# A change to a kernel

A Trainium2 kernel in raw Bass. Each change is traced through the code before it is run; then its result is given, and at the end why.

## The inputs

From the reference program:

~~~python
kernel_name = 'mk_macaron_d2_jaxref_r8_340bd6'
~~~

The reference program's inputs, by name, type and shape:

~~~text
L0_attn_x: float32 [2, 512, 256]
L0_attn_W_in: float32 [1024, 256]
L0_attn_conv_w: float32 [512, 4]
L0_attn_conv_b: float32 [512]
L0_attn_W_x: float32 [160, 512]
L0_attn_W_dt: float32 [512, 128]
L0_attn_b_dt: float32 [512]
L0_attn_A_log: float32 [512, 16]
L0_attn_Dp: float32 [512]
L0_attn_W_out: float32 [256, 512]
L0_ffn_W1: float32 [1024, 256]
L0_ffn_W2: float32 [256, 1024]
L0_ffn_W3: float32 [1024, 256]
L1_attn_Wq: float32 [256, 256]
L1_attn_bq: float32 [256]
L1_attn_Wk: float32 [256, 256]
L1_attn_bk: float32 [256]
L1_attn_Wv: float32 [256, 256]
L1_attn_bv: float32 [256]
L1_attn_Wo: float32 [256, 256]
L1_attn_bo: float32 [256]
L1_ffn_gate_w: float32 [8, 256]
L1_ffn_w1: float32 [8, 256, 176]
L1_ffn_w2: float32 [8, 176, 256]
L1_ffn_w3: float32 [8, 256, 176]
L1_ffn_sw1: float32 [256, 176]
L1_ffn_sw2: float32 [176, 256]
L1_ffn_sw3: float32 [256, 176]
~~~

## The kernel

This version passes the check below. Parts that the changes do not touch are left out, as marked.

~~~python
import concourse.bass as bass
from concourse import mybir
from contextlib import ExitStack
import numpy as np
F32 = mybir.dt.float32
BF16 = mybir.dt.bfloat16
F32R = mybir.dt.float32r
ALU = mybir.AluOpType
ACT = mybir.ActivationFunctionType
AX = mybir.AxisListType
P = 128
NB, T, D = 2, 512, 256
# ... lines 13 to 15 left out
DI, DS, DTR, DCONV = 512, 16, 128, 4
EC = DI // P
# ... lines 18 to 32 left out
SOFTPLUS_DVE, SOFTPLUS_POOL = (0, 1), (2, 3)
MAX_BANKS = (0, 7)
# ... lines 35 to 44 stand in the diff
P_SLOTS = 5
RING = 2
# ... lines 47 to 53 left out
FFN0, MAMBA, FFN1, MOE0, ATTN, MOE1 = range(6)
# ... lines 55 to 58 left out
WORK_AT = ATTN_W_AT + 7 * DC * D
# ... lines 60 to 64 left out
KEY, QUERY, VALUE = range(3)
HEAD_PARTS = ((KEY, 0), (QUERY, 0), (KEY, 1), (QUERY, 1), (VALUE, 0), (VALUE, 1))
# ... lines 67 to 79 stand in the diff
            return t
    return -1 if n < EARLY else STEPS
def up_start(i):
    return 4 * i if i < 2 else 6 * i - 4
def down_start(i):
    return 6 * i + 12 if i < UNITS - 2 else 6 * UNITS - 4 + 2 * (i - UNITS + 2)
def up_end(i):
    return up_start(i) + 3
def down_end(i):
    return down_start(i) + 1
def turn(stage, b):
    return {(ATTN, 0): 8, (MOE1, 0): 9, (ATTN, 1): 10, (MOE1, 1): 11}.get((stage, b), 2 * stage + b)
# ... lines 92 to 96 left out
def build(nc, x, W_in, conv_w, conv_b, W_x, W_dt, b_dt, A_log, Dp, W_out, W1, W2, W3, Wq, bq, Wk, bk,
          Wv, bv, Wo, bo, gate_w, w1, w2, w3, sw1, sw2, sw3, const_f, const_b, aux_q, aux_k, out):
    ctx = ExitStack()
    with ctx:
# ... lines 101 to 119 left out
        with nc.sbuf_tensor("shared", [P, SHARED], F32) as shared:
# ... lines 121 to 134 left out
        def bank(i, n=1):
            return PS[:, i * 512:(i + n) * 512]
        def cut(region, at, n, dt=F32):
# ... lines 138 to 158 left out
        WdtT, a = cut(shared, a, DI)
        WoutT, a = cut(shared, a, EC * D)
        WxbT = sigT[:, 0:EC * 96]
# ... lines 162 to 181 left out
        for name, n in (("W3", 2048), ("Win", 2048), ("Wx", 512), ("Wxb", 512), ("Wdt", 512),
                        ("Wout", 1024), ("Wq", 512), ("Wk", 512), ("Wv", 512), ("Wo", 512),
                        ("gate", 256), ("vec", 128)):
# ... lines 185 to 189 left out
        xc, a = cut(shared, WORK_AT, EC * T)
        zs, a = cut(shared, a, EC * T)
        delta, a = cut(shared, a, EC * T)
        dx, a = cut(shared, a, EC * T)
# ... lines 194 to 198 left out
        homes = [[t[:, c * T:(c + 1) * T] for c in range(EC)] for t in (xc, delta)]
        xc_of = (homes[0], homes[0][0:2] + homes[1][0:2])
        delta_of = (homes[1], homes[0][2:4] + homes[1][2:4])
        dtT, bc_rest = hc[:, 4 * T:5 * T], hst[:, 0:T]
        c_rows = hc[0:2 * DS, 5 * T:6 * T]
        def softplus_buffers(b, c):
            if c in SOFTPLUS_DVE:
                return hc[:, 2 * c * T:(2 * c + 1) * T], hc[:, (2 * c + 1) * T:(2 * c + 2) * T]
            i = SOFTPLUS_POOL.index(c)
# ... lines 208 to 255 left out
        S = {}
        S[FFN0] = S[FFN1] = stage_sems(FFN0, ("up", "silu", "prod", "high", "hid", "used"))
        for st in (MOE0, MOE1):
            S[st] = stage_sems(st, ("up", "silu", "prod", "high", "hid", "used", "score", "sig", "sigt",
                                    "comb", "combt", "combT", "cb", "mixed"))
        S[MAMBA] = stage_sems(MAMBA, ("xp", "z", "ini", "tap", "xc", "zs", "dt", "dtT", "bc", "part", "left", "dl", "abs",
# ... lines 262 to 268 left out
        def tap_at(b, c, tap):
            return b * len(ALL_TAPS) + (TAPS[b].index((c, tap)) + 1)
        S[ATTN] = stage_sems(ATTN, ("qkv", "ev", "cast", "rest", "vt", "vtok", "wroteq0", "wroteq1", "wrotek0",
                                    "wrotek1", "stacked0", "stacked1", "stacked2", "stacked3", "s1", "max",
                                    "mparts", "mt", "mrows", "mwrote0", "mwrote1", "mstacked0", "mstacked1",
                                    "s2", "p", "v4", "av", "o4", "ot", "otok", "oT_up", "oT", "rc", "vz", "bo"))
# ... lines 275 to 314 left out
        class TensorProgram:
# ... lines 316 to 411 left out
            def side_up(self, b, i, r):
                pe, f = self.pe, F
                it = 2 * SIDE_STAGE[b] + SIDE_BATCH[b]
                h, pair = divmod(i, 4)
                m = 2 * pair + r % 2
                if r == 0:
                    pe.wait_ge(xnT_ev, 2 * it + 2)
                    pe.wait_ge(f["lin"], b * UNITS + i)
# ... lines 420 to 428 left out
            def side_down(self, b, i, r):
                pe, f = self.pe, F
                h, pair = divmod(i, 4)
                m = 2 * pair + r
                if pair == 0 and r == 0:
                    if h:
# ... lines 435 to 442 stand in the diff
                for tc in range(2):
                    t = slice(r * 2 * P + tc * P, r * 2 * P + (tc + 1) * P)
# ... lines 445 to 449 left out
            def side_piece(self, b, n):
                for i in range(UNITS):
                    if up_start(i) <= n <= up_end(i):
                        return self.side_up(b, i, n - up_start(i))
                    if down_start(i) <= n <= down_end(i):
                        return self.side_down(b, i, n - down_start(i))
            def ffn(self, st, b):
                pe, s, it = self.pe, S[st], 2 * st + b
                r, preparing = int(st == FFN1), st == FFN0
# ... lines 459 to 466 stand in the diff
                        self.input_product(bank(m % 2), W1T, m * P, P, FH, b)
                        if preparing:
# ... lines 469 to 584 left out
            def mamba_input(self, b, c):
                pe, s = self.pe, S[MAMBA]
                pe.wait_ge(xnT_ev, 2 * (2 * MAMBA + b) + 2)
                if c == EC - 1:
                    if b:
                        pe.wait_ge(s["mul"], HEAD + 2 * STEPS)
                    else:
                        pe.wait_ge(resid_done, HEAD + 1)
                self.input_product(bank(XP_BANKS[b][c]), WinT, c * P, P, 2 * DI, b).then_inc(s["xp"], 1)
            def mamba_gate(self, b, c):
                self.input_product(bank(Z_BANKS[b][c]), WinT, (EC + c) * P, P, 2 * DI, b)\
                    .then_inc(S[MAMBA]["z"], 1)
            def mamba_output(self, c):
                for tc in range(TC):
                    last = nc.tensor.matmul(bank(MAMBA_OUT[tc // 2])[:, (tc % 2) * D:(tc % 2 + 1) * D],
                                            zs[:, c * T + tc * P:c * T + (tc + 1) * P],
                                            WoutT[:, c * D:(c + 1) * D], start=False,
                                            stop=(c == EC - 1 and tc % 2 == 1))
                return last
            def mamba_last_outputs(self, b):
                for c in (2, 3):
                    self.pe.wait_ge(S[MAMBA]["yf"], b * 2 + c - 1)
                    last = self.mamba_output(c)
                last.then_inc(down_done, 1)
            def mamba(self, b):
                pe, s, it = self.pe, S[MAMBA], 2 * MAMBA + b
                base = b * STEPS
                def project(o, w, width, k):
                    return nc.tensor.matmul(o[0:width, :], w[:, k * width:(k + 1) * width],
                                            xc_of[b][k], start=(k == 0), stop=(k == EC - 1))
# ... lines 615 to 620 stand in the diff
                    for n in range(4):
# ... lines 622 to 656 stand in the diff
                    nc.tensor.matmul(bank(B_BANK), pick[0:96, n:n + 1].broadcast_to([96, P]),
                                     bc_stack[0:96, :], start=True, stop=True).then_inc(s["B"], 1)
                def add_state(t):
                    pe.wait_ge(s["hc"], HEAD + base + t + 1)
                    for j in range(2):
                        last = nc.tensor.matmul(bank(SUM_BANKS[j]), ident[:, :],
                                                hc[:, (t % H_SLOTS * 2 + j) * T:(t % H_SLOTS * 2 + j + 1) * T],
                                                start=False, stop=(t % DS == DS - 1))
                    last.then_inc(s["ys"], 1)
# ... lines 666 to 670 left out
                pe.wait_ge(s["dx"], 2 * b + 1)
# ... lines 672 to 674 left out
                for t in range(STEPS):
                    if t + 1 < STEPS:
                        broadcast_b(t + 1)
                    if t == DS + 2:
                        pe.wait_ge(s["yr"], b * 4 + 2)
                        open_sums()
                    if t >= 2:
# ... lines 682 to 693 stand in the diff
                        self.mamba_input(1, t - STEPS + 2)
                def pieces(first, end):
                    for n in range(first, end):
# ... lines 697 to 723 stand in the diff
                    with pe.Fori(first, end) as g:
                        for qc in range(TC):
                            n = (qc + 1) * P
                            pe.wait_ge(s["max"], HEAD + b * 32 + g * 4 + qc - 3)
                            if qc == 2 and first == 0:
# ... lines 729 to 754 left out
                def scores(hq, j, first=False):
                    pe.wait_ge(s["p"], HEAD + b * NH + hq * 4 + (j - 1))
                    if j == 0:
                        if first:
                            pe.wait_ge(s["max"], HEAD + ((b + 1) * 32 - 2))
                        for half in range(1 if first else HALVES):
# ... lines 761 to 789 left out
                def group(hq, first=False, final=False):
                    scores(hq, 1)
                    scores(hq, 2)
                    if not first:
# ... lines 794 to 799 left out
                scores(0, 0, first=True)
                maxima_to_rows(1)
                group(0, first=True)
# ... lines 803 to 817 left out
        class ScalarProgram:
            def __init__(self, act):
                self.act = act
            def prepare(self):
                act = self.act
                nc.scalar.preload_act_table(ACT.Sqrt)
                self.norm_sd(1)
                for n, (_, _, dst) in enumerate(PREP_FIRST):
                    act.wait_ge(prep_tr, n + 1)
                    o, src = evacuation(bank(n % 4), dst)
                    nc.scalar.activation(o, src, ACT.Copy).then_inc(prep_ev, 1)
                self.norm_evacuate(1, 0)
            def prepare_w2(self):
                act = self.act
                for g in range(FM // 2):
                    act.wait_ge(w2_up, g + 1)
                    nc.scalar.activation(w2_raw2[:, g * 512:(g + 1) * 512], side_bank(g), ACT.Copy)\
                        .then_inc(w2_ev, 1)
                for g in range(FM // 2):
                    act.wait_ge(had_up, g + 1)
                    nc.scalar.activation(W2T[0][:, g * 512:(g + 1) * 512], side_bank(g), ACT.Copy).then_inc(had_hi, 1)
            def prepare_rest(self, m, i):
                for n in rest_groups(m, i):
                    self.act.wait_ge(prep_tr, len(PREP_FIRST) + n + 1)
                    o, src = evacuation(side_bank(n), PREP_REST[n][2])
                    nc.scalar.activation(o, src, ACT.Copy).then_inc(prep_ev, 1)
# ... lines 844 to 851 left out
            def norm_evacuate(self, k, target, chunks=range(DC), banks=(7, 7)):
                for ch in chunks:
                    self.act.wait_ge(xnT_tr, 2 * (k - 1) + ch + 1)
                    nc.scalar.activation(xnT_hi[:, bass.ds(target * DC * T + ch * T, T)], bank(banks[ch]), ACT.Copy)\
                        .then_inc(xnT_high, 1)
            def norm_sd(self, k, loaded=False):
                if not loaded:
# ... lines 859 to 865 stand in the diff
                    last = nc.scalar.activation(xn_tok[:, tc * D:(tc + 1) * D],
# ... lines 867 to 872 stand in the diff
                    x_ = xn_tok[:, tc * D:(tc + 1) * D]
                    last = nc.scalar.activation(x_, x_, ACT.Copy, scale=stats[:, 40 + tc:41 + tc])
                last.then_inc(xn_done, 1)
            def gate(self, s, b, count, p, rows=P):
                act, slot = self.act, p % 2
                act.wait_ge(s["up"], b * count + p + 1)
                act.wait_ge(s["hid"], HEAD + b * count + max(p - 1, 0))
                nc.scalar.activation(gated[0:rows, slot * T:(slot + 1) * T], bank(slot)[0:rows, :], ACT.Silu)\
                    .then_inc(s["silu"], 1)
            def high(self, s, b, count, p, rows=P):
# ... lines 883 to 885 left out
                nc.scalar.activation(ring[p % RING][0][0:rows, :], gated[0:rows, slot * T:(slot + 1) * T], ACT.Copy)\
                    .then_inc(s["high"], 1)
            def side_silu(self, b, i):
                act, f = self.act, F
                act.wait_ge(f["up"], b * UNITS + i + 1)
                if i >= 2:
                    act.wait_ge(*side_done(b, i - 2, "hid"))
                nc.scalar.activation(gated[:, (i % 2) * T:(i % 2 + 1) * T], bank(SIDE_GATE), ACT.Silu)
                if i >= 2:
                    act.wait_ge(*side_used(b, i - 2))
                nc.scalar.activation(side_lin[i % RING], bank(SIDE_LIN), ACT.Copy).then_inc(f["lin"], 1)
            def side_high(self, b, i):
                act, f = self.act, F
                act.wait_ge(*side_done(b, i, "prod"))
                nc.scalar.activation(ring[i % RING][0], gated[:, (i % 2) * T:(i % 2 + 1) * T], ACT.Copy)\
                    .then_inc(f["high"], 1)
            def ffn(self, st, b):
                act, s, it = self.act, S[st], 2 * st + b
# ... lines 904 to 912 stand in the diff
                        self.norm_sd(it + 2)
                        nc.scalar.preload_act_table(ACT.Silu)
                    if preparing:
                        self.prepare_rest(p, 0)
                    if p < FM:
                        self.gate(s, r, FM, p)
# ... lines 919 to 929 left out
            def head_evacuate(self, b, i, at):
# ... lines 931 to 936 left out
                elif kind == QUERY:
# ... lines 938 to 943 left out
            def head_values(self, b, c, at):
                act, s = self.act, S[ATTN]
                act.wait_ge(s["vt"], b * DC + c + 1)
                nc.scalar.activation(v_tok.rearrange("p (t d) -> p t d", t=TC)[:, :, c * P:(c + 1) * P],
                                     bank(at).rearrange("p (t d) -> p t d", t=TC), ACT.Copy).then_inc(s["vtok"], 1)
            def head_cast(self, b, c, part):
                act, s = self.act, S[ATTN]
                name = ("hi", "mid", "lo")[part]
                for x, src, parts in (("k", k32, k_parts), ("q", q32, q_parts)):
# ... lines 953 to 956 left out
                    nc.scalar.activation(part_of(parts, c, part), src[:, c * T:(c + 1) * T], ACT.Copy)\
# ... lines 958 to 971 left out
            def early_head(self):
                nc.scalar.preload_act_table(ACT.Sqrt)
# ... lines 974 to 981 left out
            def moe(self, st, b):
# ... lines 983 to 991 left out
                nc.scalar.preload_act_table(ACT.Exp)
                act.wait_ge(s["score"], b + 1)
                nc.scalar.activation(sigT[0:NE, :], bank(7)[0:NE, :], ACT.Exp, scale=-1.0).then_inc(s["sig"], 1)
                nc.scalar.preload_act_table(ACT.Silu)
                self.gate(s, b, MM, 0, rows(0))
                if early:
                    self.head_values(1, 0, 4)
                self.gate(s, b, MM, 1, rows(1))
# ... lines 1000 to 1002 left out
                for p in range(2, MM + 1):
                    if p == MM // 2 and (st, b) == (MOE0, 0):
                        self.norm_sd(it + 2)
                        nc.scalar.preload_act_table(ACT.Silu)
                    if p == 4 and late:
                        self.norm_sd(2 * ATTN + 1)
                        nc.scalar.preload_act_table(ACT.Silu)
                    if p < MM:
                        self.gate(s, b, MM, p)
                    if p == 3:
                        act.wait_ge(s["combt"], b + 1)
                        nc.scalar.activation(combT[0:3 * NE, :], bank(7)[0:3 * NE, :].bitcast(BF16)[:, 0:T],
                                             ACT.Copy).then_inc(s["combT"], 1)
# ... lines 1016 to 1022 left out
            def mamba_input(self, b, c):
                act, s = self.act, S[MAMBA]
                act.wait_ge(s["xp"], b * EC + c + 1)
                if b:
                    act.wait_ge(s["yf0"], 1)
                nc.scalar.activation(xc_of[b][c], bank(XP_BANKS[b][c]), ACT.Identity,
                                     bias=c_convb[:, c:c + 1],
                                     scale=c_convw[:, c * DCONV + 3:c * DCONV + 4]).then_inc(s["ini"], 1)
            def mamba_silu(self, b, c):
                act, s = self.act, S[MAMBA]
                act.wait_ge(s["tap"], tap_at(b, c, 0))
                x_ = xc_of[b][c]
                nc.scalar.activation(x_, x_, ACT.Silu).then_inc(s["xc"], 1)
            def mamba(self, b):
                act, s, it = self.act, S[MAMBA], 2 * MAMBA + b
                base = b * STEPS
                def chunk(t, c):
                    return t[:, c * T:(c + 1) * T]
                if b == 0:
                    act.wait_ge(prep_ev, len(PREP_FIRST) + len(PREP_REST))
                    act.wait_ge(col_ready, 1)
# ... lines 1044 to 1073 stand in the diff
                    if c in SOFTPLUS_POOL:
                        nc.scalar.activation(softplus_buffers(b, c)[0], o, ACT.Relu, bias=c_bdt[:, c:c + 1])
# ... lines 1076 to 1079 left out
                def logarithm(c):
                    act.wait_ge(s["abs"], b * EC + c + 1)
                    nc.scalar.activation(delta_of[b][c], delta_of[b][c], ACT.Exp, scale=-1.0).then_inc(s["e"], 1)
                    act.wait_ge(s["e"], b * EC + c + 1)
                    nc.scalar.activation(chunk(dx, c), delta_of[b][c], ACT.Ln, bias=1.0).then_inc(s["ln"], 1)
                def rounded(c):
                    i = SOFTPLUS_POOL.index(c)
                    low = softplus_buffers(b, c)[1]
                    act.wait_ge(s["sp"], (b * 2 + i) * 3)
                    nc.scalar.activation(low, delta_of[b][c], ACT.Identity, bias=1.0).then_inc(s["u"], 1)
                    act.wait_ge(s["u"], b * 4 + (2 * i + 1))
                    nc.scalar.activation(low, low, ACT.Identity, bias=minus_one).then_inc(s["u"], 1)
                def part(i, rows, src):
                    nc.scalar.activation(bc_stack[0:rows, :], src[0:rows, :], ACT.Copy).then_inc(s["part"], 1)
                absolute(0)
                logarithm(0)
                absolute(1)
                logarithm(1)
                act.wait_ge(s["bc"], b + 1)
                part(0, 96, bank(BC_BANK[b]))
                nc.scalar.activation(c_rows, bank(BC_BANK[b])[0:2 * DS, :], ACT.Copy).then_inc(s["crows"], 1)
                act.wait_ge(s["left"], 2 * b + 1)
                part(1, 64, bc_rest)
                absolute(2)
# ... lines 1104 to 1109 stand in the diff
                    for j in range(2):
                        c = 2 * half + j
                        if base + t >= D_SLOTS:
                            act.wait_ge(s["scan"], HEAD + 2 * (base + t - D_SLOTS) + j + 1)
                        if n == 0:
# ... lines 1115 to 1157 stand in the diff
                for half in range(HALVES):
                    act.wait_ge(s["mt"], b * HALVES + half + 1)
                    nc.scalar.activation(m_rows[0:3 * HH * TC, half * P:(half + 1) * P],
                                         bank(MAX_BANKS[half]).bitcast(BF16)[0:3 * HH * TC, 0:P], ACT.Copy)\
# ... lines 1162 to 1168 left out
                def group(hq, final=False):
# ... lines 1170 to 1177 left out
                    nc.scalar.activation(o_four, bank(6), ACT.Copy).then_inc(s["o4"], 1)
# ... lines 1179 to 1184 left out
                for c in range(DC):
                    act.wait_ge(s["oT_up"], b * DC + c + 1)
                    nc.scalar.activation(oT[c], bank(c), ACT.Copy).then_inc(s["oT"], 1)
        class VectorProgram:
# ... lines 1189 to 1245 left out
            def norm(self, b, k, free=None):
                self.norm_statistics(b)
                self.norm_scale(b, k, free)
            def norm_statistics(self, b):
# ... lines 1250 to 1265 left out
            def norm_scale(self, b, k, free=None):
                dve, rows = self.dve, self.rows_of_x(b)
                dve.wait_ge(sd_ready, k)
                self.link(nc.vector.reciprocal(stats[:, 40:44], stats[:, 36:40]))
                dve.wait_ge(xnT_tr, 2 * (k - 1))
                if free:
                    dve.wait_ge(*free)
                for tc in range(TC):
                    last = nc.vector.tensor_scalar(xn_tok[:, tc * D:(tc + 1) * D], rows[tc],
                                                   stats[:, 24 + 2 * tc:25 + 2 * tc], stats[:, 40 + tc:41 + tc],
                                                   ALU.subtract, ALU.mult)
                last.then_inc(xn_done, 1)
# ... lines 1278 to 1291 left out
            def times_gate(self, s, b, count, p, rows=P):
                slot = p % 2
                g = gated[0:rows, slot * T:(slot + 1) * T]
                self.dve.wait_ge(s["silu"], b * count + p + 1)
# ... lines 1296 to 1302 left out
            def side_prod(self, b, i):
                g = gated[:, (i % 2) * T:(i % 2 + 1) * T]
                self.dve.wait_ge(F["lin"], b * UNITS + i + 1)
                nc.vector.tensor_tensor(g, g, side_lin[i % RING], ALU.mult).then_inc(F["prod_late"], 1)
            def side_low(self, b, i):
                self.dve.wait_ge(F["high"], b * UNITS + i + 1)
                hi, lo = ring[i % RING]
                nc.vector.tensor_tensor(lo, gated[:, (i % 2) * T:(i % 2 + 1) * T], hi, ALU.subtract)\
                    .then_inc(F["hid_late"], 1)
            def side_residual(self, b, h):
                dve, f = self.dve, F
                it = 2 * SIDE_STAGE[b] + SIDE_BATCH[b]
                dve.wait_ge(*((f["down"], b + 1) if h == 0 else (down_done, it + 1)))
                at = (SIDE_BATCH[b] * TC + 2 * h) * D
                r = x_tok[:, at:at + 2 * D]
                nc.vector.scalar_tensor_tensor(r, bank(SIDE_OUT), 0.5, r, ALU.mult, ALU.add)\
                    .then_inc(f["res"] if h == 0 else resid_done, 1)
                if h:
                    dve.wait_ge(resid_done, HEAD + it + 1)
            def ffn(self, st, b):
# ... lines 1323 to 1331 stand in the diff
                            self.dve.wait_ge(ld["x1"], 16)
                        self.norm(1 - b, it + 2)
# ... lines 1334 to 1337 left out
                    if st == FFN1 and p == 0:
                        self.side_residual(1, 1)
# ... lines 1340 to 1437 left out
            def taps(self, b, chunks):
                dve, s = self.dve, S[MAMBA]
                for c, tap in TAPS[b]:
                    if c in chunks:
                        lag = DCONV - 1 - tap
                        if tap == DCONV - 2:
                            dve.wait_ge(s["ini"], b * EC + c + 1)
                        else:
                            dve.wait_ge(s["tap"], tap_at(b, c, tap + 1))
                        o = xc_of[b][c][:, lag:T]
                        nc.vector.scalar_tensor_tensor(o, bank(XP_BANKS[b][c])[:, 0:T - lag],
                                                       c_convw[:, c * DCONV + tap:c * DCONV + tap + 1],
                                                       o, ALU.mult, ALU.add).then_inc(s["tap"], 1)
            def mamba(self, b):
                dve, v, s, it = self.dve, nc.vector, S[MAMBA], 2 * MAMBA + b
                base = b * STEPS
# ... lines 1454 to 1462 left out
                def softplus(c, between):
                    dve.wait_ge(s["abs"], b * EC + c + 1)
                    pos, low = softplus_buffers(b, c)
                    v.tensor_scalar(pos, bank(DELTA_BANKS[b][c]), c_bdt[:, c:c + 1], 0.0, ALU.add, ALU.max)
# ... lines 1467 to 1473 left out
                    add_softplus(v, b, c, 3).then_inc(s["dx"], 1)
                softplus(0, lambda: None)
                dve.wait_ge(s["crows"], b + 1)
                left(0, 64, bank(BC_BANK[b]))
# ... lines 1478 to 1483 stand in the diff
                    for j in range(2):
                        c = 2 * half + j
                        dve.wait_ge(s["scan"], HEAD + 2 * (base + t - 1) + j + 1)
                        if t % DS == 0:
                            dve.wait_ge(s[("dx", "dx_p")[half]], b * 2 + j + 1)
                        v.tensor_tensor(products[:, j * T:(j + 1) * T], dx[:, c * T:(c + 1) * T], bank(B_BANK),
# ... lines 1490 to 1498 left out
                def add_skip(half):
                    dve.wait_ge(s["ys"], HEAD + base + (half + 1) * DS)
                    for j in range(2):
                        x_ = xc_of[b][2 * half + j]
                        v.scalar_tensor_tensor(x_, x_, c_D[:, 2 * half + j:2 * half + j + 1],
# ... lines 1504 to 1516 stand in the diff
                    times_b(t)
# ... lines 1518 to 1537 stand in the diff
                def maxima(first, end):
                    with dve.Fori(first, end) as g:
# ... lines 1540 to 1573 left out
                for hq in range(NH // 4):
# ... lines 1575 to 1577 left out
                    if b == 0 and hq == 1:
                        self.norm_statistics(1)
                if b == 0:
                    self.norm_scale(1, it + 2)
# ... lines 1582 to 1595 left out
        for name, rows, width, dst in (("W1", FH, D, W1T), ("W3", FH, D, W3T), ("Win", 2 * DI, D, WinT),
                                       ("Wx", DTR, DI, WxdT), ("Wdt", DI, DTR, WdtT), ("Wout", D, DI, WoutT),
# ... lines 1598 to 1604 left out
        PREP_DST["Wxb"] = [(P, WxbT.rearrange("p (k i c) -> p k i c", k=EC, i=3), "three", None)]
        PREP.append(("gate", [[(k * NE, NE, raw["gate"][0:NE, k * P:(k + 1) * P]) for k in range(DC)]]))
        PREP_DST["gate"] = [(P, gateT[:, 0:DC * NE], DC * NE, gateT[:, DC * NE:])]
        PREP.append(("vec", [[(0, VEC_ROWS, raw["vec"][0:VEC_ROWS, :])]]))
        PREP_DST["vec"] = [(P, cols[:, 16:16 + VEC_ROWS], VEC_ROWS, None)]
        PREP_LOAD = {n: n for n in ("W1", "W3", "Win", "Wdt", "Wout", "gate", "vec")}
# ... lines 1611 to 1613 left out
        def evacuation(src, dst):
# ... lines 1615 to 1617 left out
            elif kind:
# ... lines 1619 to 1631 left out
        def _(sp):
# ... lines 1633 to 1652 left out
            def state_rows(b):
                s = S[MAMBA]
# ... lines 1655 to 1657 left out
                for t in range(STEPS):
                    sp.wait_ge(s["hc"], HEAD + b * STEPS + t - 1)
# ... lines 1660 to 1664 left out
            sp.wait_ge(down_done, 2 * MAMBA + 2)
# ... lines 1666 to 1722 left out
        def _(pool):
            def side_low(b, i):
                f = F
                pool.wait_ge(f["high"], b * UNITS + i + 1)
                hi, lo = ring[i % RING]
                nc.gpsimd.tensor_tensor(lo, gated[:, (i % 2) * T:(i % 2 + 1) * T], hi, ALU.subtract)\
                    .then_inc(f["hid"], 1)
            def side_prod(b, i):
                g = gated[:, (i % 2) * T:(i % 2 + 1) * T]
                pool.wait_ge(F["lin"], b * UNITS + i + 1)
                nc.gpsimd.tensor_tensor(g, g, side_lin[i % RING], ALU.mult).then_inc(F["prod"], 1)
            def mamba(b):
                s = S[MAMBA]
                base = b * STEPS
                if b == 0:
                    for i in range(2):
                        side_prod(0, i)
                        side_low(0, i)
                pool.wait_ge(s["dx"], (b + 1) * 2)
                pool.wait_ge(s["cst"], (b + 1) * 16)
                def softplus(i, step):
                    c = SOFTPLUS_POOL[i]
                    if step == 0:
                        pool.wait_ge(s["u"], b * 4 + (2 * i + 2))
                    else:
                        pool.wait_ge(s["sp"], (b * 2 + i) * 3 + step)
                    if step == 2:
                        pool.wait_ge(s["ln"], b * EC + c + 1)
                    add_softplus(nc.gpsimd, b, c, step).then_inc(s["sp"] if step < 3 else s["dx_p"], 1)
                for t in range(STEPS):
# ... lines 1753 to 1756 left out
                    nc.gpsimd.tensor_tensor(
                        hc[:, u * 2 * T:(u + 1) * 2 * T].rearrange("p (c t) -> p c t", c=2),
# ... lines 1759 to 1784 stand in the diff
                for src, hi, lo in pieces:
# ... lines 1786 to 1791 left out
                for src, hi, lo in pieces:
# ... lines 1793 to 1831 left out
        def _(act):
            act.dma_start(cb[:, :], const_b).then_inc(ld["const"], 16)
            act.dma_start(raw["gate"][0:NE, :], gate_w).then_inc(ld["gate"], 16)
# ... lines 1835 to 1947 left out
~~~

## The check

Each version is built for the chip and then run in the instruction-level simulator with its race detector on. The run must end, and the outputs must be finite and agree with the reference within bounds. A version can fail by a data race, a semaphore race, a deadlock, NaN or inf, wrong values, a read of memory that it has not written, or a refusal by the build. The simulator fills memory that was never written with NaN and refuses most reads of bytes that still belong to an earlier tile. The race detector takes semaphore waits and drains, with what follows from them, as order. Queue order serves between TensorE's matmuls and transposes, except in the row-tile case below; on another engine it does not order a compute instruction's write after an earlier compute instruction's read, whatever the distance. It also counts as data races, when nothing orders them, two engines on one PSUM bank and 32-partition quadrant, reads included; two matmuls from different row tiles of one tiling mode into one bank and quadrant; and two Pool instructions in which different Q7 cores both read or both write the same 16 partitions, the cores being counted from each operand's start partition. A wait on an engine's compute instruction covers its earlier compute instructions. Most reads of SBUF or PSUM bytes last written under another tensor's name are refused, padding included.

## Change 1, to the kernel above

~~~diff
--- before.py
+++ after.py
@@ -35,10 +35,12 @@
 B_BANK = 0
 PRODUCT_BANK = 2
 SUM_BANKS = (4, 5)
-SOFTPLUS_AT = (2, 4, 6, 8, 10, 11, 12, 13)
+SOFTPLUS_AT = ((2, 4, 6, 8, 10, 11, 12, 13), (1, 2, 3, 4, 6, 7, 8, 9))
 MAMBA_OUT = (2, 3)
-XP_BANKS, Z_BANKS, DELTA_BANKS = ((4, 5, 0, 2), (7, 1, 6, 0)), ((3, 4, 5, 0), (7, 1, 6, 7)), ((0, 3, 4, 5), (0, 1, 4, 5))
-DT_BANK, BC_BANK = (6, 7), (2, 6)
+XP_BANKS, Z_BANKS, DELTA_BANKS = ((4, 5, 0, 2), (7, 1, 6, 0)), ((3, 4, 0, 6), (6,) * 4), ((6, 5, 3, 4), (0, 6, 4, 5))
+DT_BANK, BC_BANK = (6, 7), (2, 1)
+GATE_AT = (0, 4, 8, 10)
+GATE_OUT = {3: (0,), 7: (1,), 9: (2,), 11: (3,)}
 SIDE_GATE, SIDE_LIN, SIDE_OUT = 7, 1, 6
 STEPS = 2 * DS
 D_SLOTS, H_SLOTS = 3, 3
@@ -67,13 +69,14 @@
 LATE_BANKS, EARLY_BANKS = (7,) * 6, (1, 3, 4, 7, 1, 3)
 UNITS = 8
 PIECES = 6 * UNITS
-LEAD, EARLY, LOOPED = 8, 14, 32
-SIDE_START = 10
+LEAD, EARLY, LOOPED = 8, 10, 40
+SIDE_START = 7
 ON_VECTOR = 6
 def pieces_at(b, t):
     if b == 0:
-        return range(min(EARLY + 3 * max(t - 1, 0) // 2, PIECES), min(EARLY + 3 * t // 2, PIECES))
-    return range(min(3 * max(t - SIDE_START, 0) // 2, LOOPED), min(3 * max(t + 1 - SIDE_START, 0) // 2, LOOPED))
+        first, end = (min(EARLY + 2 * n, EARLY + 4 + 3 * (n - 1) // 2, PIECES) for n in (t, t + 1))
+        return range(first, end)
+    return range(min(8 * max(t - SIDE_START, 0) // 5, LOOPED), min(8 * max(t + 1 - SIDE_START, 0) // 5, LOOPED))
 def step_of(b, n):
     for t in range(STEPS):
         if n in pieces_at(b, t):
@@ -435,8 +438,10 @@
                         pe.wait_ge(f["res"], b + 1)
                     elif b:
                         pe.wait_ge(resid_done, HEAD + 2)
+                        pe.wait_ge(S[MAMBA]["zs"], 6 + EC)
                     else:
                         pe.wait_ge(resid_done, HEAD + 1)
+                        pe.wait_ge(S[MAMBA]["zs"], EC)
                     nc.tensor.matmul(bank(SIDE_OUT), ident_b[:, :], zero_b[:, :], start=True, stop=False)
                 pe.wait_ge(*side_done(b, i, "hid"))
                 hi, lo = ring[i % RING]
@@ -459,8 +464,6 @@
                 pe.wait_ge(xnT_ev, 2 * it + 2)
                 for m in range(FM + 2):
                     if st == FFN1 and m == 1:
-                        for n in (PIECES - 2, PIECES - 1):
-                            self.side_piece(1, n)
                         pe.wait_ge(resid_done, HEAD + it)
                     if m < FM:
                         pe.wait_ge(s["prod"], HEAD + r * FM + max(m - 1, 0))
@@ -615,6 +618,12 @@
                 def step_input(k):
                     pe.wait_ge(s["xc"], b * EC + k + 1)
                     return project(bank(DT_BANK[b]), WxdT, DTR, k)
+                def row_input(k):
+                    pe.wait_ge(s["xc"], b * EC + k + 1)
+                    return project(bank(BC_BANK[b]), WxbT, 96, k)
+                def step_output(c):
+                    nc.tensor.matmul(bank(DELTA_BANKS[b][c]), WdtT[:, c * P:(c + 1) * P], dtT, start=True, stop=True)\
+                        .then_inc(s["dl"], 1)
                 if b == 0:
                     pe.wait_ge(prep_ev, len(PREP_FIRST) + len(PREP_REST))
                     pe.wait_ge(prep_low, len(PREP_FIRST) + REST_LOWS[-1])
@@ -622,35 +631,53 @@
                         self.side_piece(0, n)
                     for ch in range(DC):
                         self.norm_transpose(it + 1, ch, at=2 + ch)
-                    for n in range(4, LEAD):
+                    for n in range(4, LEAD - 2):
                         self.side_piece(0, n)
-                    for c in range(EC):
-                        self.mamba_input(0, c)
-                for c in range(EC):
-                    if b == 0:
-                        if c:
-                            pe.wait_ge(s["tap"], tap_at(b, c - 1, 0))
-                        self.mamba_gate(0, c)
-                        if c:
-                            step_input(c - 1)
-                    elif c:
-                        step_input(c - 1)
-                step_input(EC - 1).then_inc(s["dt"], 1)
-                if b == 0:
-                    pe.wait_ge(s["zs"], EC)
-                pe.wait_ge(s["dtT"], b + 1)
-                for c in range(EC):
-                    if c == 2:
-                        for k in range(EC):
-                            last = project(bank(BC_BANK[b]), WxbT, 96, k)
-                        last.then_inc(s["bc"], 1)
-                        if b:
-                            self.mamba_last_outputs(0)
-                    nc.tensor.matmul(bank(DELTA_BANKS[b][c]), WdtT[:, c * P:(c + 1) * P], dtT, start=True, stop=True)\
-                        .then_inc(s["dl"], 1)
-                if b == 0:
+                    self.mamba_input(0, 0)
+                    self.mamba_input(0, 1)
+                    for n in range(LEAD - 2, LEAD):
+                        self.side_piece(0, n)
+                    self.mamba_input(0, 2)
+                    self.mamba_input(0, 3)
+                    step_input(0)
+                    self.mamba_gate(0, 0)
+                    step_input(1)
+                    self.mamba_gate(0, 1)
+                    step_input(2)
+                    step_input(3).then_inc(s["dt"], 1)
+                    row_input(0)
+                    pe.wait_ge(s["dtT"], 1)
+                    step_output(0)
+                    step_output(1)
+                    for k in range(1, EC):
+                        last = row_input(k)
+                    last.then_inc(s["bc"], 1)
+                    pe.wait_ge(s["zs"], 2)
+                    step_output(2)
+                    step_output(3)
+                    self.mamba_gate(0, 2)
                     for n in range(LEAD, EARLY):
                         self.side_piece(0, n)
+                    pe.wait_ge(s["dx"], 1)
+                    self.mamba_gate(0, 3)
+                    pe.wait_ge(s["zs"], 3)
+                else:
+                    step_input(0)
+                    step_input(1)
+                    row_input(0)
+                    row_input(1)
+                    self.mamba_output(0)
+                    step_input(2)
+                    step_input(3).then_inc(s["dt"], 1)
+                    row_input(2)
+                    row_input(3).then_inc(s["bc"], 1)
+                    pe.wait_ge(s["dtT"], 2)
+                    step_output(0)
+                    step_output(1)
+                    self.mamba_output(1)
+                    self.mamba_last_outputs(0)
+                    step_output(2)
+                    step_output(3)
                 def broadcast_b(t):
                     pe.wait_ge(s["mul"], HEAD + 2 * (base + t))
                     n = t % DS
@@ -682,12 +709,11 @@
                         add_state(t - 2)
                     for n in pieces_at(b, t):
                         self.side_piece(b, n)
-                    if b == 1 and t < EC:
-                        if t == EC - 1:
-                            pe.wait_ge(s["zs"], EC + 1)
-                        self.mamba_gate(1, t)
-                    if t == (27, 6)[b]:
-                        pe.wait_ge(s["zs"], (b + 1) * EC)
+                    if b == 1 and t in GATE_AT:
+                        c = GATE_AT.index(t)
+                        pe.wait_ge(s["zs"], 6 + c)
+                        self.mamba_gate(1, c)
+                    if t == (27, 4)[b]:
                         for ch in range(DC):
                             self.norm_transpose(it + 2, ch, at=(SIDE_GATE, SIDE_LIN)[ch])
                     if b == 0 and t >= STEPS - 2:
@@ -697,27 +723,23 @@
                         self.side_piece(1, n)
                 if b == 0:
                     self.mamba_input(1, 2)
+                    self.mamba_input(1, 3)
                 pe.wait_ge(s["scan"], HEAD + 2 * (base + STEPS))
                 for j in range(2):
                     nc.tensor.matmul(bank(MAMBA_OUT[j]), ident_b[:, :], zero_b[:, :], start=True, stop=False)
                 pe.wait_ge(s["yf0"], b + 1)
-                if b == 0:
-                    add_state(STEPS - 2)
-                    self.mamba_input(1, 3)
-                    add_state(STEPS - 1)
+                if b == 1:
                     self.mamba_output(0)
+                add_state(STEPS - 2)
+                add_state(STEPS - 1)
+                if b == 1:
                     self.mamba_output(1)
-                else:
-                    self.mamba_output(0)
-                    add_state(STEPS - 2)
-                    add_state(STEPS - 1)
-                    self.mamba_output(1)
-                    pieces(LOOPED, LOOPED + 1)
+                    pieces(LOOPED, PIECES - 6)
                     self.mamba_last_outputs(1)
-                    pieces(LOOPED + 1, PIECES - 4)
+                    pieces(PIECES - 6, PIECES - 2)
                     for ch in range(DC):
                         self.norm_transpose(it + 3, ch, at=4 + ch)
-                    pieces(PIECES - 4, PIECES - 2)
+                    pieces(PIECES - 2, PIECES)
             def attention(self, b):
                 pe, s, it = self.pe, S[ATTN], 2 * ATTN + b
                 def scores_by_query(first, end, quad, before):
@@ -859,7 +881,7 @@
                     nc.scalar.preload_act_table(ACT.Sqrt)
                 self.act.wait_ge(var_ready, k)
                 nc.scalar.activation(stats[:, 36:40], stats[:, 32:36], ACT.Sqrt).then_inc(sd_ready, 1)
-            def norm_scale(self, k, b):
+            def norm_centre(self, k, b):
                 act = self.act
                 act.wait_ge(xnT_tr, 2 * (k - 1))
                 for tc in range(TC):
@@ -867,6 +889,8 @@
                                                 x_tok[:, (b * TC + tc) * D:(b * TC + tc + 1) * D], ACT.Identity,
                                                 bias=stats[:, 48 + tc:49 + tc])
                 last.then_inc(centred, 1)
+            def norm_scale(self, k):
+                act = self.act
                 act.wait_ge(centred, k - 3)
                 act.wait_ge(rstd_ready, k - 3)
                 for tc in range(TC):
@@ -904,9 +928,7 @@
                 r, preparing = int(st == FFN1), st == FFN0
                 nc.scalar.preload_act_table(ACT.Silu)
                 if st == FFN1:
-                    self.side_silu(1, UNITS - 1)
                     self.norm_evacuate(it + 1, 1, banks=(4, 5))
-                    self.side_high(1, UNITS - 1)
                 self.gate(s, r, FM, 0)
                 for p in range(1, FM + 1):
                     if p == FM // 2:
@@ -1044,30 +1066,35 @@
                     self.norm_sd(it + 1)
                 nc.scalar.preload_act_table(ACT.Silu)
                 def gate(c):
-                    act.wait_ge(s["z"], b * EC + c + 1)
+                    act.wait_ge(s["z"], c + 1)
                     nc.scalar.activation(chunk(zs, c), bank(Z_BANKS[b][c]), ACT.Silu).then_inc(s["zs"], 1)
                 if b == 0:
                     self.side_silu(0, 0)
                     self.norm_evacuate(it + 1, 0, banks=(2, 3))
                     self.side_high(0, 0)
+                    self.mamba_input(0, 0)
+                    self.mamba_input(0, 1)
                     self.side_silu(0, 1)
-                    for c in range(3):
-                        self.mamba_input(0, c)
-                    self.side_high(0, 1)
+                    self.mamba_input(0, 2)
                     self.mamba_silu(0, 0)
                     self.mamba_input(0, 3)
-                    for c in range(1, EC):
-                        gate(c - 1)
-                        self.mamba_silu(0, c)
-                    gate(EC - 1)
+                    self.mamba_silu(0, 1)
+                    self.side_high(0, 1)
+                    gate(0)
+                    self.mamba_silu(0, 2)
+                    gate(1)
+                    self.mamba_silu(0, 3)
                 else:
                     for c in range(EC):
                         self.mamba_input(1, c)
                     for c in range(EC):
                         self.mamba_silu(1, c)
+                nc.scalar.preload_act_table_set("natural_log_exp_and_others")
                 act.wait_ge(s["dt"], b + 1)
                 nc.scalar.activation(dtT, bank(DT_BANK[b]), ACT.Copy).then_inc(s["dtT"], 1)
-                nc.scalar.preload_act_table_set("natural_log_exp_and_others")
+                def raw_gate(c):
+                    act.wait_ge(s["z"], b * EC + c + 1)
+                    nc.scalar.activation(chunk(zs, c), bank(Z_BANKS[b][c]), ACT.Copy).then_inc(s["zs"], 1)
                 def absolute(c):
                     o = bank(DELTA_BANKS[b][c])
                     act.wait_ge(s["dl"], b * EC + c + 1)
@@ -1104,6 +1131,9 @@
                 act.wait_ge(s["left"], 2 * b + 2)
                 part(2, 32, bc_rest)
                 absolute(3)
+                if b == 0:
+                    raw_gate(2)
+                    raw_gate(3)
                 act.wait_ge(a_ready, 2)
                 def step(t):
                     half, n = divmod(t, DS)
@@ -1115,43 +1145,45 @@
                             act.wait_ge(s[("dx", "dx_p")[half]], b * 2 + j + 1)
                         nc.scalar.activation(decay[t % D_SLOTS][:, j * T:(j + 1) * T], delta_of[b][c], ACT.Exp,
                                              scale=c_A[:, n + c * DS:n + c * DS + 1]).then_inc(s["dA"], 1)
-                def silu(i):
+                def silu(i, gates):
                     nc.scalar.preload_act_table(ACT.Silu)
                     self.side_silu(b, i)
+                    if gates:
+                        act.wait_ge(s["zs"], (EC, 6 + EC)[b])
+                    for c in gates:
+                        nc.scalar.activation(chunk(zs, c), chunk(zs, c), ACT.Silu).then_inc(s["zs"], 1)
                     nc.scalar.preload_act_table_set("natural_log_exp_and_others")
                 for t in range(STEPS):
                     step(t)
                     for i in range(2 * (1 - b), UNITS):
-                        if step_of(b, up_end(i)) + 5 == t:
+                        if step_of(b, up_end(i)) + 4 == t:
                             self.side_high(b, i)
-                        if (1 if b == 0 and i == 2 else step_of(b, up_end(i)) + 3) == t:
+                        if step_of(b, up_end(i)) + 3 == t:
                             if b == 1 and i == 0:
                                 act.wait_ge(s["sp"], 4 * 3 - 1)
-                            silu(i)
-                    if t in (2, 8):
-                        logarithm(2 + t // 8)
-                        rounded(2 + t // 8)
-                    if t == (27, 4)[b]:
+                            silu(i, {(0, 2): (2, 3), (1, 0): (0, 1), (1, 1): (2, 3)}.get((b, i), ()))
+                    if t in ((2, 8), (1, 5))[b]:
+                        logarithm(2 + t // 5)
+                        rounded(2 + t // 5)
+                    if b == 1:
+                        for c in GATE_OUT.get(t, ()):
+                            raw_gate(c)
+                    if t == (27, 2)[b]:
                         nc.scalar.preload_act_table(ACT.Sqrt)
                         self.norm_sd(it + 2, loaded=True)
-                        self.norm_scale(it + 2, 1 - b)
-                        if b:
-                            nc.scalar.preload_act_table(ACT.Silu)
-                            for c in range(EC):
-                                gate(c)
                         nc.scalar.preload_act_table_set("natural_log_exp_and_others")
-                    if t == (30, 9)[b]:
+                        self.norm_centre(it + 2, 1 - b)
+                    if t == (27, 3)[b]:
+                        self.norm_scale(it + 2)
+                    if t == (30, 6)[b]:
                         self.norm_evacuate(it + 2, 1 - b, banks=(SIDE_GATE, SIDE_LIN))
                 if b == 1:
                     nc.scalar.preload_act_table(ACT.Silu)
-                    for i in range(UNITS - 2):
-                        if step_of(b, up_end(i)) + 3 >= STEPS:
-                            self.side_silu(b, i)
-                        if step_of(b, up_end(i)) + 5 >= STEPS:
-                            self.side_high(b, i)
                     self.side_silu(b, UNITS - 2)
+                    self.side_high(b, UNITS - 2)
+                    self.side_silu(b, UNITS - 1)
                     self.norm_sd(it + 3)
-                    self.side_high(b, UNITS - 2)
+                    self.side_high(b, UNITS - 1)
             def attention(self, b):
                 act, s, it = self.act, S[ATTN], 2 * ATTN + b
                 nc.scalar.preload_act_table(ACT.Exp)
@@ -1323,9 +1355,7 @@
                 s, it = S[st], 2 * st + b
                 r, preparing = int(st == FFN1), st == FFN0
                 if st == FFN1:
-                    self.side_prod(1, UNITS - 1)
                     self.norm_low(it + 1, 1, banks=(4, 5))
-                    self.side_low(1, UNITS - 1)
                 for p in range(FM + 1):
                     if p == FM // 2:
                         if preparing:
@@ -1478,6 +1508,7 @@
                 softplus(1, lambda: left(1, 32, bc_rest))
                 if b:
                     self.residual(2 * MAMBA, 0, 1.0, MAMBA_OUT)
+                    self.norm_statistics(0)
                 def times_b(t):
                     half = t // DS
                     dve.wait_ge(s["B"], base + t + 1)
@@ -1504,13 +1535,13 @@
                                                bank(SUM_BANKS[j]), ALU.mult, ALU.add).then_inc(s["yr"], 1)
                 for t in range(STEPS):
                     for h in range(2):
-                        if step_of(b, down_end(4 * h + 3)) + 1 == t:
+                        if step_of(b, down_end(4 * h + 3)) + 2 == t:
                             self.side_residual(b, h)
-                    if t == (24, 1)[b]:
-                        self.norm_statistics(1 - b)
-                    if t == (26, 4)[b]:
+                    if b == 0 and t == 25:
+                        self.norm_statistics(1)
+                    if t == (26, 3)[b]:
                         self.norm_root(it + 2)
-                    if t == (29, 8)[b]:
+                    if t == (29, 7)[b]:
                         self.norm_low(it + 2, 1 - b, banks=(SIDE_GATE, SIDE_LIN))
                     if t == DS + 2:
                         add_skip(0)
@@ -1518,20 +1549,21 @@
                     scan(t)
                 if b == 0:
                     self.taps(1, range(EC))
-                for h in range(2):
-                    if STEPS <= step_of(b, down_end(4 * h + 3)) + 1 and down_end(4 * h + 3) < LOOPED:
-                        self.side_residual(b, h)
+                if b == 1:
+                    self.side_prod(1, UNITS - 2)
                 add_skip(1)
                 for j in range(2):
                     c = slice((2 + j) * T, (3 + j) * T)
                     dve.wait_ge(s["yr"], (b + 1) * 4 - 1 + j)
+                    dve.wait_ge(s["zs"], (6, 14)[b])
                     v.tensor_tensor(zs[:, c], xc_of[b][2 + j], zs[:, c], ALU.mult).then_inc(s["yf"], 1)
                 if b == 1:
+                    self.side_low(1, UNITS - 2)
+                    self.side_prod(1, UNITS - 1)
                     self.residual(it, b, 1.0, MAMBA_OUT)
                     self.norm_statistics(1)
-                    self.side_prod(1, UNITS - 2)
                     self.norm_scale(1, it + 3)
-                    self.side_low(1, UNITS - 2)
+                    self.side_low(1, UNITS - 1)
             def attention(self, b):
                 dve, v, s, it = self.dve, nc.vector, S[ATTN], 2 * ATTN + b
                 v4 = v_four.rearrange("p (k j e) -> p k j e", k=TC, j=4)
@@ -1759,26 +1791,21 @@
                         hst[:, (t % 2) * 2 * T:(t % 2 + 1) * 2 * T].rearrange("p (c t) -> p c t", c=2),
                         c_bc[:, (t % 2) * T:(t % 2 + 1) * T].unsqueeze(1).broadcast_to([P, 2, T]),
                         ALU.mult).then_inc(s["hc"], 1)
-                    if t in SOFTPLUS_AT:
-                        softplus(*divmod(SOFTPLUS_AT.index(t), 4))
-                    for i in range(2 * (1 - b), UNITS):
-                        if step_of(b, up_end(i)) + 3 == t:
+                    if t in SOFTPLUS_AT[b]:
+                        softplus(*divmod(SOFTPLUS_AT[b].index(t), 4))
+                    for i in (range(2, UNITS), range(ON_VECTOR))[b]:
+                        if step_of(b, up_end(i)) + 2 == t:
                             side_low(b, i)
-                        if max(step_of(b, up_end(i)) + 1, 1 - b) == t and t < STEPS - 1:
+                        if step_of(b, up_end(i)) + 1 == t:
                             side_prod(b, i)
                     if t in (DS + 3, DS + 5):
                         j = (t - DS - 3) // 2
                         c = slice(j * T, (j + 1) * T)
                         pool.wait_ge(s["yr"], b * 4 + j + 1)
+                        pool.wait_ge(s["zs"], (j + 1, 6 + EC + j + 1)[b])
                         ins = nc.gpsimd.tensor_tensor(zs[:, c], xc_of[b][j], zs[:, c], ALU.mult)
                         if j:
                             ins.then_inc(s["yf0"], 1)
-                if b == 1:
-                    for i in range(ON_VECTOR):
-                        if step_of(b, up_end(i)) + 1 >= STEPS - 1:
-                            side_prod(b, i)
-                        if step_of(b, up_end(i)) + 3 >= STEPS:
-                            side_low(b, i)
             zero = cols[:, 49:50]
             halved = [0]
             def halve(pieces):
~~~

### Trace

1. Hunks in order.
- Constants: `SOFTPLUS_AT` becomes per batch. Z, DELTA and BC banks move. `GATE_AT`, `GATE_OUT` are new.
- `EARLY` 10, `LOOPED` 40, `SIDE_START` 7, with new `pieces_at`.
- PE `side_down`: extra waits on `zs` before bank 6 is opened.
- PE `ffn`: the two last side pieces leave.
- PE `mamba`: new preamble with `row_input` and `step_output`; batch 1 gates into bank 6 at t = 0, 4, 8, 10; `norm_transpose` at t = 4; new tail.
- ACT: `norm_scale` split in two; `raw_gate` copies into `zs`, SiLU comes later inside `silu(i, gates)`; tail with units 6 and 7.
- DVE: statistics, root, residual and tail positions; a `zs` wait before the last multiply.
- Pool: new positions for `side_prod` and `side_low`, `zs` waits, tail loop removed.

2. Count of `zs`. Batch 0: `gate(0)`, `gate(1)` give 2, raw gates 4, and `silu(2, (2, 3))` gives 6. Batch 1: raw gates 7 to 10, SiLU of 0 and 1 gives 12, of 2 and 3 gives 14. Pool waits 1, 2 and 11, 12; DVE waits 6 and 14. The constants agree with these totals.

3. Batch 0 banks. Does `mamba_gate(0, 1)` overwrite bank 4 while taps read it? `step_input(1)` has waited `xc` at 2, behind chunk 0's taps. `step_output(0)` takes bank 6, DT's bank, after `dtT` 1. Banks 3 and 4 are reused after `pe.wait_ge(s["zs"], 2)`. `mamba_gate(0, 3)` takes bank 6 after `dx` 1, so softplus(0) has read it. Bank 0 is released by `zs` 3. These accesses are ordered.

4. Bank 5 now holds chunk 1's delta, read by DVE, and is also a sum bank. The opening of the sums is partly left out. DVE's `pos` read is printed ahead of the left-out middle of `softplus`; if `between` runs there, left 2 leads to ACT `part(2)`, `absolute(3)`, `raw_gate(2)`, `zs` 3, and PE waits for that. No fault shows in printed lines.

5. Batch 1 banks. BC bank 1 was XP of chunk 1; `row_input(0)` follows `step_input(1)`, behind `xc` 6. `mamba_gate(1, 0)` at t = 0 writes bank 6, read by softplus(1). `broadcast_b(1)` has already waited for `mul` of step 0, which follows softplus(1) on DVE, and a wait on an engine's compute instruction covers its earlier compute instructions. Ordered.

6. Side pieces for batch 0. t = 0: n = 0 gives min(10, 12) = 10, n = 1 gives 12, so pieces 10, 11. t = 1: 12, 13. t = 2: 14, 15. Piece 14 is `side_up(0, 3, 0)` and waits `lin` 3, from ACT's `silu(2)` at t = 3. ACT `step(3)` needs only the scan of step 0, and B for step 3 was issued before the pieces. It moves on. A middle case: unit 4 ends with piece 23 at t = 7, silu at t = 10, piece 26 at t = 9; ACT needs scan 7, reachable. Piece 47 falls in t = 23, residual at t = 25, before the statistics.

7. Side pieces for batch 1, with `8 * max(t - 7, 0) // 5` up to `8 * max(t - 6, 0) // 5`:
- t = 7: 0 to 1, piece 0.
- t = 8: 1 to 3, pieces 1, 2.
- t = 9: 3 to 4, piece 3.
- t = 10: 4 to 6, pieces 4, 5.
- t = 31: 38 to 40, pieces 38, 39.
`up_end(0)` = 3, so `step_of` is 9, and ACT's `silu(0, (0, 1))` comes at t = 12.

8. What does piece 4 need? `up_start(1)` = 4, so it is `side_up(1, 1, 0)`, which runs `pe.wait_ge(f["lin"], b * UNITS + i)`, that is 9. Batch 0's eight `side_silu` calls give 8. The ninth increment is only `side_silu(1, 0)`, in ACT at t = 12. Hence PE stands still at t = 10 until ACT gets to t = 12.

9. Can ACT get there? At t = 11 `GATE_OUT` holds `11: (3,)`, so `raw_gate(3)` runs `act.wait_ge(s["z"], b * EC + c + 1)`, that is z at 8. z rises only in `mamba_gate`: four from batch 0, then batch 1's at PE steps 0, 4, 8 and 10. The eighth is `mamba_gate(1, 3)` at t = 10.

10. Place of that gate in PE's step: `for n in pieces_at(b, t): self.side_piece(b, n)` is emitted first, then `if b == 1 and t in GATE_AT:`. At t = 10 piece 4 therefore stands ahead of `mamba_gate(1, 3)` in PE's queue. The cycle: PE waits `lin` 9; ACT must pass `raw_gate(3)` to raise it; that needs z 8; PE raises z only behind its `lin` wait. No other engine raises either semaphore. The instruction after a blocked wait cannot be issued past it in the same program.

11. Earlier gates: at t = 8 piece 1, 2 are r = 1 and 2 of unit 0 with no new `lin` wait, and `zs` 8 comes from ACT t = 7. Gate 2 gets out at t = 9. Only the fourth gate is caught. Does piece 0 at t = 7 block? It needs `xnT_ev`, fed by ACT's evacuation at t = 6 and DVE's `norm_low` at t = 7, neither behind PE's step 7.

12. Remaining places. The norm at t = 2, 3, 4: DVE's root at t = 3 waits on ACT's `norm_sd` at t = 2, then ACT scales and PE transposes; no cycle. `rounded(3)` at t = 5 waits `sp` 9, given by Pool at t = 3. In the tail piece 38 waits `lin` 15, which ACT's tail `side_silu(6)` supplies without needing PE's step 31. Sound, but never arrived at.

13. Weighing: the printed waits close a cycle between PE step 10 and ACT step 11 of batch 1 on every schedule, and no race or wrong bank was found ahead of it. The forecast is a hang in the second Mamba batch.

Verdict before the run: it deadlocks (chance of passing: 3 in 100).

### Result

The version deadlocked.

~~~text
DeadlockException: Deadlock detected!
simulate(): machine quiescent with 53 timeline(s) still parked — deadlock:
  core 0 I-1442: parked on SemWait { wait: SyncWait { sync_type: semaphore, id: 179, ant_name: Some("s1_z"), wait_mode: sem_ge_imm, wait_value: Some(8), wait_reg: None }, receive_overhead_ns: 8 }
  core 0 I-164: parked on SemWait { wait: SyncWait { sync_type: semaphore, id: 205, ant_name: Some("s1_hc"), wait_mode: sem_ge_imm, wait_value: Some(48), wait_reg: None }, receive_overhead_ns: 0 }
  core 0 I-3145: parked on SemWait { wait: SyncWait { sync_type: semaphore, id: 197, ant_name: Some("s1_B"), wait_mode: sem_ge_imm, wait_value: Some(45), wait_reg: None }, receive_overhead_ns: 11 }
[cut]
~~~

## Trying a fix

Steps 8 to 10 hold. `I-1442`, parked on `s1_z` at 8, is ACT's `raw_gate(3)`; `s1_B` at 45 fits DVE's `times_b(12)`, as PE stands in step 10. The message is cut before any `lin` wait. The fourth gate has to be issued ahead of piece 4.

~~~diff
--- before.py
+++ after.py
@@ -708,10 +708,10 @@
                     if t >= 2:
                         add_state(t - 2)
-                    for n in pieces_at(b, t):
-                        self.side_piece(b, n)
                     if b == 1 and t in GATE_AT:
                         c = GATE_AT.index(t)
                         pe.wait_ge(s["zs"], 6 + c)
                         self.mamba_gate(1, c)
+                    for n in pieces_at(b, t):
+                        self.side_piece(b, n)
                     if t == (27, 4)[b]:
                         for ch in range(DC):
~~~

At t = 10 the gate needs only `zs` 9, from ACT step 9, and then raises z to 8. ACT passes step 11 and supplies `lin` 9 at step 12, where it needs scan 9, already reachable. Bank 6 is still opened only after `zs` 10. No count changes. The risk is what the hang hid: later side units, the new tail, and buffers shared in left-out lines. The printed waits there close no cycle. Chance of passing: 75 in 100.

The patched version passed the check.

The pass confirms that issuing the gate first ends the hang, and that the later side units and the tail hold in the simulator; the patched version was not run on a chip. The patch cures the fault by real order. It keeps all of the change except the order inside a PE step: at t = 8 and t = 10 the side pieces now stand behind the gate's `zs` wait.

## Why change 1 failed

The rule is the code's own: two programs must not each hold, behind a wait, the increment that the other's wait needs. A chip would hang too, since the waits cannot be satisfied. Before the change batch 1's gates were issued at t < `EC`, while its side pieces in the loop began only at `SIDE_START` = 10, so no gate stood behind a batch 1 `lin` wait.

The trace in hindsight. The forecast was right, and by the real cause. Steps 8 to 10 decided it.

Step 4 rested on left-out lines of `softplus` and the opening of the sums. The failing run leaves batch 1's tail untested; the pass of the patched version, which keeps those lines, speaks for it in the simulator only.

To carry over. When production of a value is moved into a loop beside other queued work, write down for each engine its waits and increments in the order of its queue. Then follow each wait to the increment that satisfies it, and check that this increment does not stand, directly or through other engines, behind a wait that needs something queued after the first wait.
